# A change to a kernel

A Trainium2 kernel in Tile for eight cores. Each change is traced through the code before it is run; then its result is given, and at the end why.

## The inputs

From the reference program:

~~~python
kernel_name = 'mk_flamingo_gated_d1_seqx_r4_9298f4'
~~~

The reference program's inputs, by name, type and shape, before any split over the cores:

~~~text
x: bfloat16 [1, 2048, 256]
ctx_1024: bfloat16 [1, 1601, 256]
g_xattn: bfloat16 [1]
g_ffn: bfloat16 [1]
L0_xattn_Wq: bfloat16 [256, 256]
L0_xattn_bq: bfloat16 [256]
L0_xattn_Wk: bfloat16 [256, 256]
L0_xattn_bk: bfloat16 [256]
L0_xattn_Wv: bfloat16 [256, 256]
L0_xattn_bv: bfloat16 [256]
L0_xattn_Wo: bfloat16 [256, 256]
L0_xattn_bo: bfloat16 [256]
L0_ffn_router_weight: bfloat16 [8, 256]
L0_ffn_gate_up_proj: bfloat16 [8, 256, 256]
L0_ffn_down_proj: bfloat16 [8, 256, 128]
L0_ffn_shared_gate_w: bfloat16 [512, 256]
L0_ffn_shared_up_w: bfloat16 [512, 256]
L0_ffn_shared_down_w: bfloat16 [256, 512]
L0_ffn_shared_expert_gate_w: bfloat16 [1, 256]
~~~

## The kernel

This version passes the check below.

~~~python
import contextlib
import numpy as np
import concourse.bass as bass
import concourse.tile as tile
from concourse import mybir
from concourse.masks import make_identity
BF = mybir.dt.bfloat16
F32 = mybir.dt.float32
U32 = mybir.dt.uint32
ACT = mybir.ActivationFunctionType
ALU = mybir.AluOpType
ET = mybir.EngineType
NK = 1601
NKT = 13
H = 16
KCH = [(0, 256), (256, 768), (768, 1280), (1280, 1601)]
FILL0 = {
    1: [("k", 1, 0), ("k", 1, 1)],
    2: [("v", 0)],
    3: [("v", 1)],
    5: [("k", 2, 0)],
    7: [("k", 2, 1), ("v", 2)],
    9: [("v", 3)],
    11: [("k", 3, 0), ("v", 4)],
    12: [("q0",), ("wr",)],
    13: [("k", 3, 1)],
    14: [("kb",), ("q1", 0)],
    15: [("v", 5), ("q1", 1)],
    16: [("xa", 0)],
    17: [("vz",)],
    18: [("xx", 0)],
    19: [("late",)],
    20: [("xb", 0)],
    25: [("xa", 1), ("xx", 1)],
    29: [("xb", 1)],
}
COLS = {"k": 1024, "v": 1024, "q0": 256, "q1": 256, "late": 0, "wr": 32, "vz": 1024, "xa": 0, "xx": 0, "kb": 0, "xb": 272}
STEPS1 = {23: 1, 24: 1, 27: 1, 28: 1, 29: 1, 30: 1, 31: 1, 32: 1, 33: 1, 34: 1, 35: 1, 36: 1, 37: 1, 38: 1, 39: 1}
DEN_LO, DEN_HI = 1e-30, 1e30
SPLIT = 4
WARM_HEAD = (5, 1, 2)
WARM_COLS = 1350
WARM_O = {2: 1, 3: 1, 20: 1, 21: 2, 22: 1}
WARM_TAIL = (8, 2, 6, 0)
def input_shard_spec():
    return {"x": (None, ("core_a", "core_b", "hbm"), None)}
def kernel(tc, ins, outs):
    nc = tc.nc
    out = outs[0]
    x = ins["x"]
    ctx = ins["ctx_1024"]
    es = contextlib.ExitStack()
    with es:
        es.enter_context(tc.manual_schedule(engines={ET.Pool, ET.PE, ET.DVE, ET.Activation}))
        W = es.enter_context(tc.sbuf_pool(name="w", bufs=1))
        wk = es.enter_context(tc.sbuf_pool(name="wk", bufs=2))
        PP = es.enter_context(tc.sbuf_pool(name="pp", bufs=6))
        PO = es.enter_context(tc.psum_pool(name="po", bufs=2))
        ps_es = contextlib.ExitStack()
        PS = ps_es.enter_context(tc.psum_pool(name="ps", bufs=1))
        def wt(shape, dt, name):
            return W.tile(shape, dt, name=name)
        xs = wt([128, 2, 256], BF, "xs")
        nc.sync.dma_start(xs[:], x[0].rearrange("(t p) f -> p t f", p=128))
        wqk = wt([128, 2, 2, 256], BF, "wqk")
        nc.scalar.dma_start(wqk[:, 0], ins["L0_xattn_Wk"][:, :].rearrange("(a p) f -> p a f", p=128))
        nc.scalar.dma_start(wqk[:, 1], ins["L0_xattn_Wq"][:, :].rearrange("(a p) f -> p a f", p=128))
        WkT = wt([128, 2, 256], BF, "WkT")
        WqT = wt([128, 2, 256], BF, "WqT")
        WvT = wt([128, 2, 256], BF, "WvT")
        WoT = wt([128, 2, 272], BF, "WoT")
        ctxT = wt([128, 2, 1616], BF, "ctxT")
        WguT = wt([128, 2, 2048], BF, "WguT")
        WdT = wt([128, 1, 2048], BF, "WdT")
        WsgT = wt([128, 2, 512], BF, "WsgT")
        WsuT = wt([128, 2, 512], BF, "WsuT")
        WsdT = wt([128, 4, 256], BF, "WsdT")
        def tdma(dst, src):
            nc.sync.dma_start_transpose(dst, src)
        tdma(ctxT[:, :, 0:256], ctx[0, 0:256, :])
        tdma(ctxT[:, :, 256:768], ctx[0, 256:768, :])
        tdma(WvT[:], ins["L0_xattn_Wv"][:, :])
        tdma(ctxT[:, :, 768:1600], ctx[0, 768:1600, :])
        tdma(WoT[:, :, 0:256], ins["L0_xattn_Wo"][:, :])
        gu = ins["L0_ffn_gate_up_proj"][:, :, :].rearrange("e i h -> (e i) h")
        tdma(WsgT[:], ins["L0_ffn_shared_gate_w"][:, :])
        tdma(WsuT[:], ins["L0_ffn_shared_up_w"][:, :])
        tdma(WguT[:, :, 0:1024], gu[0:1024])
        tdma(WguT[:, :, 1024:2048], gu[1024:2048])
        tdma(WsdT[:], ins["L0_ffn_shared_down_w"][:, :])
        tdma(WdT[:], ins["L0_ffn_down_proj"][:, :, :].rearrange("e h i -> (e h) i"))
        zz = wt([128, 512], BF, "zz")
        nc.vector.memset(zz[:], 0.0)
        ones = wt([128, 1], BF, "ones")
        nc.vector.memset(ones[:], 1.0)
        nh = wt([128, 1], F32, "nh")
        nc.vector.memset(nh[:], -0.5)
        scr = wt([128, 2], F32, "scr")
        nc.scalar.activation(scr[:, 0:1], zz[:, 0:1], ACT.Exp)
        ident = wt([128, 128], BF, "ident")
        make_identity(nc, ident[:])
        iota = np.zeros((128, 20), np.float32)
        par = (np.arange(128) // 16) % 2
        iota[:, 0] = 0.25 * (par == 0)
        iota[:, 1] = 0.25 * (par == 1)
        iota[:, 2:10] = np.arange(8)[None, :]
        iota[:, 16:20] = np.arange(128)[:, None] // 32 == np.arange(4)[None, :]
        cst = wt([128, 20], F32, "cst")
        tab = nc.inline_tensor(iota)
        nc.gpsimd.dma_start(cst[:], tab[:])
        bcol = wt([128, 2, 2], BF, "bcol")
        nc.gpsimd.dma_start(bcol[:, 0, :], ins["L0_xattn_bk"][:].rearrange("(m p) -> p m", p=128))
        nc.gpsimd.dma_start(bcol[:, 1, :], ins["L0_xattn_bq"][:].rearrange("(m p) -> p m", p=128))
        gg = wt([128, 2], BF, "gg")
        nc.gpsimd.dma_start(gg[:, 0:1], ins["g_xattn"][:].partition_broadcast(128))
        def dummy(dst, n):
            nc.tensor.matmul(dst, zz[:, 0:128], zz[:, 0:n], start=True, stop=True)
        def rstd(dst, var):
            ve = wk.tile([128, 1], F32, name="ve")
            nc.vector.tensor_scalar(ve[:], var, 1e-5, None, ALU.add)
            nc.gpsimd.tensor_tensor(dst, ve[:], nh[:], ALU.pow)
        dS = PS.tile([128, 2, 512], F32, name="sB")
        for _ in range(WARM_HEAD[0]):
            dummy(dS[:, 0, :], 512)
        mv = wt([128, 2, 2], F32, "mv")
        rs = wt([128, 2], F32, "rs")
        for t in range(2):
            st = wk.tile([128, 6], F32, name="st")
            nc.vector.bn_stats(st[:], xs[:, t, :])
            nc.vector.bn_aggr(mv[:, t, :], st[:])
            rstd(rs[:, t:t + 1], mv[:, t, 1:2])
        def xnorm(t):
            xn = wk.tile([128, 256], BF, name="xn")
            nc.vector.tensor_scalar(xn[:], xs[:, t, :], mv[:, t, 0:1], rs[:, t:t + 1], ALU.subtract, ALU.mult)
            return xn
        for c in range(2):
            tp = PO.tile([128, 2, 128], BF, name="o")
            for a in range(2):
                nc.tensor.transpose(tp[:, a, :], wqk[:, 0, a, c * 128:(c + 1) * 128], ident[:])
            nc.scalar.copy(WkT[:, c, :].rearrange("p (a f) -> p a f", a=2), tp[:])
        bkq = wt([128, 2, 2], F32, "bkq")
        nc.gpsimd.tensor_copy(bkq[:], bcol[:])
        nc.gpsimd.dma_start(gg[:, 1:2], ins["g_ffn"][:].partition_broadcast(128))
        bvb = wt([128, 256], BF, "bvb")
        nc.gpsimd.dma_start(bvb[:], ins["L0_xattn_bv"][:].partition_broadcast(128))
        V = wt([128, NKT, H, 17], BF, "V")
        nc.gpsimd.memset(V[:, :, :, 16:17], 1.0)
        Vz = wt([128, H, 17], BF, "Vz")
        Vzv = Vz[:].rearrange("p (a j r) e -> p a j r e", j=2, r=2)
        vb = wt([128, H, 17], F32, "vb")
        nc.gpsimd.memset(Vz[:], 0.0)
        nc.gpsimd.memset(Vz[0:64].rearrange("p (a j r) e -> p a j r e", j=2, r=2)[:, :, 0, :, 16:17], 1.0)
        nc.gpsimd.memset(Vz[64:128].rearrange("p (a j r) e -> p a j r e", j=2, r=2)[:, :, 1, :, 16:17], 1.0)
        nc.gpsimd.memset(vb[:, :, 16:17], 1.0)
        kblk = wt([128, 2, 4], BF, "kblk")
        identf = wt([128, 128], F32, "identf")
        nc.gpsimd.tensor_copy(identf[:], ident[:])
        bob = wt([128, 256], BF, "bob")
        nc.gpsimd.dma_start(bob[:], ins["L0_xattn_bo"][:].partition_broadcast(128))
        wr = wt([16, 256], BF, "wr")
        nc.gpsimd.dma_start(wr[0:8, :], ins["L0_ffn_router_weight"][:, :])
        nc.gpsimd.dma_start(wr[8:9, :], ins["L0_ffn_shared_expert_gate_w"][:, :])
        nc.gpsimd.dma_start(
            ctxT[:, :, 1600:1601],
            ctx[0, 1600:1601, :].rearrange("o (c p) -> p c o", p=128),
        )
        ctxD = wt([128, 2, 2, 64], BF, "ctxD")
        nc.gpsimd.tensor_copy(ctxD[:], ctxT[:, :, 1536:1600].unsqueeze(2).to_broadcast([128, 2, 2, 64]))
        KT = wt([128, 2, 1664], BF, "KT")
        tg = wt([128, 2], F32, "tg")
        bvt = wt([128, 256], F32, "bvt")
        def kproj_mm(ch, m, dst=None):
            k0, k1 = KCH[ch]
            kp = PO.tile([128, 512], F32, name="o") if dst is None else dst
            for c in range(2):
                nc.tensor.matmul(kp[:, 0:k1 - k0], WkT[:, c, m * 128:(m + 1) * 128], ctxT[:, c, k0:k1],
                                 start=(c == 0), stop=(c == 1))
            return kp
        def kproj_ev(kp, ch, m, eng="v"):
            k0, k1 = KCH[ch]
            if eng == "v":
                nc.vector.tensor_scalar(KT[:, m, k0:k1], kp[:, 0:k1 - k0], bkq[:, 0, m:m + 1], None, ALU.add)
            else:
                nc.scalar.activation(KT[:, m, k0:k1], kp[:, 0:k1 - k0], ACT.Identity, bias=bkq[:, 0, m:m + 1])
        def vproj(i):
            kts = [kt for kt in (2 * i, 2 * i + 1) if kt < NKT]
            n = min(128, NK - kts[0] * 128)
            w = len(kts)
            vp = PO.tile([128, 2, 256], F32, name="o")
            for a, kt in enumerate(kts):
                for c in range(2):
                    nc.tensor.matmul(vp[0:n, a, :], ctxT[:, c, kt * 128:kt * 128 + n], WvT[:, c, :],
                                     start=(c == 0), stop=(c == 1))
            nc.vector.scalar_tensor_tensor(
                V[0:n, kts[0]:kts[0] + w, :, 0:16],
                vp[0:n, 0:w, :].rearrange("p a (h d) -> p a h d", d=16), tg[0:n, 0:1],
                bvt[0:n, :].rearrange("p (h d) -> p h d", d=16).unsqueeze(1).to_broadcast([n, w, 16, 16]),
                ALU.mult, ALU.add)
        def vlast():
            lp = PO.tile([128, 2, 256], F32, name="o")
            for a in range(2):
                for c in range(2):
                    sel = ctxD[:, c].rearrange("p a k -> p (a k)") if a == 0 else \
                        ctxT[:, c, 1600:1601].to_broadcast([128, 128])
                    nc.tensor.matmul(lp[:, a, :], sel, WvT[:, c, :], start=(c == 0), stop=(c == 1))
            for a in range(2):
                r = slice(64 * a, 64 * a + 64)
                v = "p (a j r d) -> p a j r d"
                for b in range(2):
                    nc.vector.scalar_tensor_tensor(
                        Vzv[r, :, a, b, 0:16], lp[r, 0, :].rearrange(v, j=2, r=2, d=16)[:, :, a, b], tg[r, 0:1],
                        bvt[r, :].rearrange(v, j=2, r=2, d=16)[:, :, a, b], ALU.mult, ALU.add)
            nc.vector.scalar_tensor_tensor(
                vb[:, :, 0:16], lp[:, 1, :].rearrange("p (h d) -> p h d", d=16), tg[:, 0:1],
                bvt[:].rearrange("p (h d) -> p h d", d=16), ALU.mult, ALU.add)
        xnT = wt([128, 2, 256], BF, "xnT")
        Qb = wt([128, 2, 2, 256], BF, "Qb")
        def q_in(t, xn):
            tp = PO.tile([128, 2, 128], BF, name="o")
            for c in range(2):
                nc.tensor.transpose(tp[:, c, :], xn[:, c * 128:(c + 1) * 128], ident[:])
            nc.vector.tensor_copy(xnT[:, :, t * 128:(t + 1) * 128], tp[:])
        def q_mm(t, m):
            qp = PO.tile([128, 128], F32, name="o")
            for c in range(2):
                nc.tensor.matmul(qp[:], WqT[:, c, m * 128:(m + 1) * 128], xnT[:, c, t * 128:(t + 1) * 128],
                                 start=(c == 0), stop=(c == 1))
            return qp
        def q_ev(qp, t, m):
            ts = slice(t * 128, (t + 1) * 128)
            nc.vector.scalar_tensor_tensor(
                Qb[:, m, :, ts], qp[:].unsqueeze(1).to_broadcast([128, 2, 128]), bkq[:, 1, m:m + 1],
                cst[:, 0:2].unsqueeze(2).to_broadcast([128, 2, 128]), ALU.add, ALU.mult)
        for _ in range(WARM_HEAD[1]):
            dummy(dS[:, 0, :], 512)
        tq = PS.tile([128, 4, 128], BF, name="pv")
        for c in range(2):
            for a in range(2):
                nc.tensor.transpose(tq[:, 2 * c + a, :], wqk[:, 1, a, c * 128:(c + 1) * 128], ident[:])
        nc.scalar.copy(WqT[:].rearrange("p c (a f) -> p (c a) f", a=2), tq[:])
        q_in(0, xnorm(0))
        kk = PS.tile([128, 3, 512], F32, name="sA")
        for m in range(2):
            kproj_mm(0, m, kk[:, m, :])
        for m in range(2):
            kproj_ev(kk[:, m, :], 0, m, "s")
        for m in range(2):
            q_ev(q_mm(0, m), 0, m)
        for _ in range(WARM_HEAD[2]):
            dummy(dS[:, 0, :], 512)
        xn1 = xnorm(1)
        qg = wt([128, 2], F32, "qg")
        nc.scalar.activation(tg[:, 0:1], gg[:, 0:1], ACT.Tanh)
        def gates():
            nc.vector.tensor_scalar(bvt[:], bvb[:], tg[:, 0:1], None, ALU.mult)
            nc.scalar.activation(tg[:, 1:2], gg[:, 1:2], ACT.Tanh)
            for i, v in enumerate((0.25, 0.5)):
                nc.gpsimd.tensor_scalar(qg[:, i:i + 1], tg[:, 1:2], v, None, ALU.mult)
        xb = wt([128, 2, 256], F32, "xb")
        xbc = wt([128, 256], F32, "xbc")
        wos = wt([128, 2], F32, "wos")
        mvb = wt([128, 2], F32, "mvb")
        wrT = wt([128, 2, 9], F32, "wrT")
        def run_fill(u):
            if u[0] == "v":
                vproj(u[1])
            elif u[0] == "vz":
                vlast()
            elif u[0] == "wr":
                wp = PO.tile([128, 2, 16], BF, name="o")
                for c in range(2):
                    nc.tensor.transpose(wp[:, c, 0:9], wr[0:9, c * 128:(c + 1) * 128], ident[0:9, 0:9])
                nc.vector.tensor_copy(wrT[:], wp[:, :, 0:9])
            elif u[0] == "kb":
                for m in range(2):
                    nc.vector.tensor_tensor(kblk[:, m, :], KT[:, m, 1600:1601].to_broadcast([128, 4]), cst[:, 16:20],
                                            ALU.mult)
            elif u[0] == "xx":
                extra_x(u[1])
            elif u[0] == "xa":
                extra_a(u[1])
            elif u[0] == "xb":
                extra_b(u[1])
            elif u[0] == "k":
                kproj_ev(kproj_mm(u[1], u[2]), u[1], u[2])
            elif u[0] == "q0":
                q_in(1, xn1)
            elif u[0] == "q1":
                q_ev(q_mm(1, u[1]), 1, u[1])
            else:
                for t in range(2):
                    nc.vector.scalar_tensor_tensor(xb[:, t, :], bob[:], tg[:, 0:1], xs[:, t, :], ALU.mult, ALU.add)
                st = wk.tile([128, 6], F32, name="st")
                nc.vector.bn_stats(st[:], xb[:, 1, :])
                nc.vector.bn_aggr(mvb[:], st[:])
                nc.vector.tensor_scalar(xbc[:], xb[:, 1, :], mvb[:, 0:1], None, ALU.subtract)
                nc.vector.reduce_sum(wos[:], WoT[:, :, 0:256], axis=mybir.AxisListType.X)
                nc.vector.tensor_scalar(WoT[:, :, 256:257], wos[:].unsqueeze(2), 1.0 / 256, None, ALU.mult)
        SZ = {"sA": 3, "sB": 2}
        def emit_s(t, tag, g):
            nb = len(g)
            S = PS.tile([128, SZ[tag], 512], F32, name=tag)
            for m in range(2):
                for b, (kt, j) in enumerate(g):
                    whole = kt < NKT - 1
                    for a in range(1 if whole else 2):
                        i = j if whole else 2 * j + a
                        p = slice(0, 128) if whole else slice(64 * a, 64 * a + 64)
                        r = slice(32 * i, 32 * i + 32)
                        nc.tensor.matmul(
                            S[p, b, m * 256:(m + 1) * 256].rearrange("p (r q) -> p r q", r=2),
                            KT[r, m, kt * 128:kt * 128 + (128 if whole else 64)],
                            Qb[r, m, :, t * 128:(t + 1) * 128], start=True, stop=True)
            P = PP.tile([128, 3, 512], BF, name="P")
            nc.scalar.activation(P[:, 0:nb, :], S[:, 0:nb, :], ACT.Exp)
            return P
        pvs = {}
        def emit_pv(t, g, P, first, last):
            if first:
                pvs[t] = PS.tile([128, 512], F32, name="pv")
            pv = pvs[t]
            pvm = pv[:, 0:272].rearrange("p (a j r e) -> p a j r e", j=2, r=2, e=17)
            k, tot = 0, 4 * len(g)
            for b, (kt, j) in enumerate(g):
                for c4 in range(4):
                    h = (c4 // 2) * 8 + 2 * j + (c4 % 2)
                    if kt < NKT - 1:
                        o, v = pv[:, h * 17:(h + 1) * 17], V[:, kt, h, :]
                    else:
                        o, v = pvm[:, (c4 // 2) * 2 + j, :, c4 % 2, :], Vzv[:, (c4 // 2) * 2 + j, :, c4 % 2, :]
                    nc.tensor.matmul(o, P[:, b, c4 * 128:(c4 + 1) * 128], v, start=(first and k == 0),
                                     stop=(last and k == tot - 1), skip_group_check=True)
                    k += 1
        exs, p16s = {}, {}
        def extra_a(t):
            lx = PO.tile([128, 2, 4, 2], F32, name="o")
            for m in range(2):
                for pr in range(2):
                    nc.tensor.matmul(lx[:, m, :, pr], Qb[:, m, pr, t * 128:(t + 1) * 128], kblk[:, m, :],
                                     start=True, stop=True)
            p16 = wk.tile([128, H], F32, name="p16")
            nc.scalar.activation(p16[:], lx[:].rearrange("p m j r -> p (m j r)"), ACT.Exp)
            p16s[t] = p16
        def extra_x(t):
            exs[t] = wk.tile([128, H, 17], BF, name="ex")
            nc.vector.tensor_tensor(exs[t][:], vb[:], p16s[t][:].unsqueeze(2).to_broadcast([128, H, 17]), ALU.mult)
        def extra_b(t):
            nc.tensor.matmul(pvs[t][:, 0:272], ident[:], exs[t][:].rearrange("p h e -> p (h e)"), start=False, stop=False,
                             skip_group_check=True)
        def warm_pv(t, k):
            for _ in range(k):
                nc.tensor.matmul(pvs[t][:, 272:512], zz[:, 0:128], zz[:, 0:240], start=False, stop=False,
                                 skip_group_check=True)
        mines = [wt([128, 256], BF, "mine0"), wt([128, 258], BF, "mine1")]
        cnt = wt([128, 2], F32, "cnt")
        def in_range(t, dn):
            ge = wk.tile([128, 16], F32, name="ge")
            nc.vector.tensor_scalar(ge[:], dn, DEN_LO, None, ALU.is_ge)
            ok = wk.tile([128, 16], F32, name="ok")
            nc.vector.scalar_tensor_tensor(ok[:], dn, DEN_HI, ge[:], ALU.is_le, ALU.mult)
            nc.vector.reduce_sum(cnt[:, t:t + 1], ok[:], axis=mybir.AxisListType.X)
        def ffn(pv, xbt, dst, tail, warm, t=None):
            sc = 1 if tail else 0
            pvv = pv[:, 0:272].rearrange("p (h e) -> p h e", e=17)
            den = wk.tile([128, 16], F32, name="den")
            rec = wk.tile([128, 16], F32, name="rec")
            nc.vector.reciprocal(rec[:], pvv[:, :, 16])
            att = wk.tile([128, 16, 16], F32, name="att")
            nc.vector.tensor_tensor(att[:], pvv[:, :, 0:16], rec[:].unsqueeze(2).to_broadcast([128, 16, 16]), ALU.mult)
            nc.vector.tensor_copy(den[:], pvv[:, :, 16])
            yield 0
            warm(0)
            af = att[:].rearrange("p h d -> p (h d)")
            tp = PO.tile([128, 2, 128], F32, name="o")
            for c in range(2):
                nc.tensor.transpose(tp[:, c, :], af[:, c * 128:(c + 1) * 128], identf[:])
            aH = wk.tile([128, 2, 128], BF, name="aH")
            aL = wk.tile([128, 2, 128], BF, name="aL")
            nc.vector.tensor_copy(aH[:], tp[:])
            nc.vector.tensor_tensor(aL[:], tp[:], aH[:], ALU.subtract)
            yield 256
            warm(1)
            wo = PO.tile([128, 256], F32, name="o")
            for k, a in enumerate((aH, aL)):
                for c in range(2):
                    nc.tensor.matmul(wo[:], a[:, c, :], WoT[:, c, 0:256], start=(k == 0 and c == 0),
                                     stop=(k == 1 and c == 1))
            x1 = wk.tile([128, 256], F32, name="x1")
            nc.vector.tensor_tensor(x1[:], wo[:], xbt, ALU.add)
            st = wk.tile([128, 6], F32, name="st")
            nc.vector.bn_stats(st[:], x1[:])
            mv2 = wk.tile([128, 2], F32, name="mv2")
            nc.vector.bn_aggr(mv2[:], st[:])
            rs2 = wk.tile([128, 1], F32, name="rs2")
            rstd(rs2[:], mv2[:, 1:2])
            xn2 = wk.tile([128, 256], BF, name="xn2")
            nc.vector.tensor_scalar(xn2[:], x1[:], mv2[:, 0:1], rs2[:], ALU.subtract, ALU.mult)
            xn2f = wk.tile([128, 256], F32, name="xn2f")
            nc.vector.tensor_scalar(xn2f[:], x1[:], mv2[:, 0:1], rs2[:], ALU.subtract, ALU.mult)
            yield 1024
            warm(2)
            tp2 = PO.tile([128, 2, 128], BF, name="o")
            for c in range(2):
                nc.tensor.transpose(tp2[:, c, :], xn2[:, c * 128:(c + 1) * 128], ident[:])
            xT = wk.tile([128, 2, 128], BF, name="xT")
            nc.vector.tensor_copy(xT[:], tp2[:])
            tp3 = PO.tile([128, 2, 128], F32, name="o")
            for c in range(2):
                nc.tensor.transpose(tp3[:, c, :], xn2f[:, c * 128:(c + 1) * 128], identf[:])
            xTf = wk.tile([128, 2, 128], F32, name="xTf")
            if tail:
                nc.scalar.copy(xTf[:], tp3[:])
            else:
                nc.vector.tensor_copy(xTf[:], tp3[:])
            if t is not None:
                in_range(t, den[:])
            yield 512
            actT = wk.tile([128, 12, 128], BF, name="actT")
            cwb = []
            wv = wk.tile([128, 1], F32, name="wv")
            x1s = wk.tile([128, 256], F32, name="x1s")
            lg = wk.tile([128, 2], F32, name="lg")
            mf = wk.tile([128, 2], F32, name="mf")
            th2 = wk.tile([128, 2], F32, name="th2")
            cwh = wk.tile([128, 8], BF, name="cwh")
            AB = wk.tile([128, 4, 8], F32, name="AB")
            def router_a():
                lp = PO.tile([128, 16], F32, name="o")
                for c in range(2):
                    nc.tensor.matmul(lp[:, 0:9], xTf[:, c, :], wrT[:, c, :], start=(c == 0), stop=(c == 1))
                mx = wk.tile([128, 8], F32, name="mx")
                mi = wk.tile([128, 8], U32, name="mi")
                nc.vector.max(mx[:], lp[:, 0:8])
                nc.vector.tensor_tensor(lg[:, 0:1], mx[:, 1:2], mx[:, 0:1], ALU.subtract)
                nc.vector.max_index(mi[:], mx[:], lp[:, 0:8])
                nc.vector.tensor_copy(lg[:, 1:2], lp[:, 8:9])
                nc.vector.tensor_copy(mf[:], mi[:, 0:2])
                nc.vector.tensor_tensor(AB[:, 0:2, :], cst[:, 2:10].unsqueeze(1).to_broadcast([128, 2, 8]),
                                        mf[:].unsqueeze(2).to_broadcast([128, 2, 8]), ALU.is_equal)
                nc.vector.tensor_tensor(AB[:, 2, :], AB[:, 0, :], AB[:, 1, :], ALU.add)
                nc.vector.tensor_tensor(AB[:, 3, :], AB[:, 1, :], AB[:, 0, :], ALU.subtract)
            def router_b():
                nc.scalar.activation(th2[:], lg[:, 0:2], ACT.Tanh, scale=0.5)
                nc.vector.scalar_tensor_tensor(cwh[:], AB[:, 3, :], th2[:, 0:1], AB[:, 2, :], ALU.mult, ALU.add)
                nc.vector.tensor_scalar(wv[:], th2[:, 1:2], 1.0, qg[:, sc:sc + 1], ALU.add, ALU.mult)
            def bcast(i):
                cb = PO.tile([128, 4, 128], F32, name="o")
                for k in range(4):
                    e = 4 * i + k
                    nc.tensor.matmul(cb[:, k, :], cwh[:, e:e + 1].to_broadcast([128, 128]), ident[:],
                                     start=True, stop=True)
                cwb.append(cb)
            def down(fs, ks, lo=0, hi=99):
                for n, k in enumerate(ks):
                    if not lo <= n < hi:
                        continue
                    rhs = WdT[:, 0, k * 256:(k + 1) * 256] if k < 8 else WsdT[:, k - 8, :]
                    nc.tensor.matmul(fs, actT[:, k, :], rhs, start=(n == 0), stop=(n == len(ks) - 1))
            if t is None:
                act = wk.tile([128, 12, 128], BF, name="act")
                def token_mm(w, o):
                    T = PO.tile([128, 512], F32, name="o")
                    for c in range(2):
                        nc.tensor.matmul(T[:], xT[:, c, :], w[:, c, o:o + 512], start=(c == 0), stop=(c == 1))
                    return T
                def glu(o, G, U, shp):
                    th = wk.tile([128, 512], BF, name="thx")
                    thv = th[:, 0:shp[0] * 128].rearrange("p (e f) -> p e f", f=128)
                    nc.scalar.activation(thv, G, ACT.Tanh, scale=0.5)
                    a = wk.tile([128, 4, 128], F32, name="a4")
                    nc.vector.scalar_tensor_tensor(a[:, 0:shp[0], :], thv, 1.0, G, ALU.add, ALU.mult)
                    nc.vector.tensor_tensor(o, a[:, 0:shp[0], :], U, ALU.mult)
                router_a()
                router_b()
                for p in range(4):
                    T = token_mm(WguT, p * 512)[:].rearrange("p (e g f) -> p e g f", e=2, g=2)
                    b2 = wk.tile([128, 2, 128], F32, name="b2")
                    glu(b2[:], T[:, :, 0, :], T[:, :, 1, :], (2,))
                    nc.vector.tensor_tensor(act[:, 2 * p:2 * p + 2, :], b2[:],
                                            cwh[:, 2 * p:2 * p + 2].unsqueeze(2).to_broadcast([128, 2, 128]), ALU.mult)
                G, U = token_mm(WsgT, 0), token_mm(WsuT, 0)
                glu(act[:, 8:12, :], G[:].rearrange("p (e f) -> p e f", f=128), U[:].rearrange("p (e f) -> p e f", f=128), (4,))
                for b in range(3):
                    T = PO.tile([128, 4, 128], BF, name="o")
                    for k in range(4):
                        nc.tensor.transpose(T[:, k, :], act[:, 4 * b + k, :], ident[:])
                    nc.vector.tensor_copy(actT[:, 4 * b:4 * b + 4, :], T[:])
                fs = PO.tile([128, 256], F32, name="o")
                down(fs[:], range(8, 12))
                nc.vector.scalar_tensor_tensor(x1s[:], fs[:], wv[:], x1[:], ALU.mult, ALU.add)
                fe = PO.tile([128, 256], F32, name="o")
                down(fe[:], range(8))
                nc.vector.scalar_tensor_tensor(dst, fe[:], qg[:, sc:sc + 1], x1s[:], ALU.mult, ALU.add)
            elif not tail:
                bx = wk.tile([128, 8, 128], F32, name="bx")
                def gu_unit(p):
                    T = PO.tile([128, 4, 128], F32, name="o")
                    if p < 4:
                        ws = [(WguT, (2 * p + i) * 256 + 128 * k) for k in range(2) for i in range(2)]
                    else:
                        ws = [(w, (p - 4) * 256 + 128 * i) for w in (WsgT, WsuT) for i in range(2)]
                    for s, (w, o) in enumerate(ws):
                        for c in range(2):
                            nc.tensor.matmul(T[:, s, :], w[:, c, o:o + 128], xT[:, c, :],
                                             start=(c == 0), stop=(c == 1))
                    a = wk.tile([128, 2, 128], F32, name="a")
                    th = wk.tile([128, 2, 128], BF, name="th")
                    nc.scalar.activation(th[:], T[:, 0:2, :], ACT.Tanh, scale=0.5)
                    nc.vector.scalar_tensor_tensor(a[:], th[:], 1.0, T[:, 0:2, :], ALU.add, ALU.mult)
                    o = actT[:, 2 * p:2 * p + 2, :] if p >= 4 else bx[:, 2 * p:2 * p + 2, :]
                    nc.vector.tensor_tensor(o, a[:], T[:, 2:4, :], ALU.mult)
                router_a()
                yield 128
                gu_unit(4)
                yield 1024
                router_b()
                gu_unit(5)
                yield 1024
                for p in range(4):
                    gu_unit(p)
                    yield 1024
                fs = PO.tile([128, 256], F32, name="o")
                down(fs[:], range(8, 12))
                nc.vector.scalar_tensor_tensor(x1s[:], fs[:], wv[:], x1[:], ALU.mult, ALU.add)
                yield 1024
                for i in range(2):
                    bcast(i)
                    nc.vector.tensor_tensor(actT[:, 4 * i:4 * i + 4, :], bx[:, 4 * i:4 * i + 4, :], cwb[i][:], ALU.mult)
                    yield 512
                fe = PO.tile([128, 256], F32, name="o")
                down(fe[:], range(8), 0, 4)
                yield 1024
                down(fe[:], range(8), 4, 8)
                nc.vector.scalar_tensor_tensor(dst, fe[:], qg[:, sc:sc + 1], x1s[:], ALU.mult, ALU.add)
        def tail_ffn(warm):
            pvv = pvs[1][:, 0:272].rearrange("p (h e) -> p h e", e=17)
            rec = wk.tile([128, 16], F32, name="rec")
            nc.vector.reciprocal(rec[:], pvv[:, :, 16])
            att = wk.tile([128, 16, 16], F32, name="att")
            for c in range(2):
                hs = slice(8 * c, 8 * c + 8)
                nc.vector.tensor_tensor(att[:, hs, :], pvv[:, hs, 0:16],
                                        rec[:, hs].unsqueeze(2).to_broadcast([128, 8, 16]), ALU.mult)
            den = wk.tile([128, 16], F32, name="den")
            nc.vector.tensor_copy(den[:], pvv[:, :, 16])
            yield
            warm(0)
            af = att[:].rearrange("p h d -> p (h d)")
            aH, aL, tps = [], [], []
            for c in range(2):
                tp = PO.tile([128, 128], F32, name="o")
                nc.tensor.transpose(tp[:], af[:, c * 128:(c + 1) * 128], identf[:])
                tps.append(tp)
                aH.append(wk.tile([128, 128], BF, name="aH%d" % c))
                aL.append(wk.tile([128, 128], BF, name="aL%d" % c))
            nc.vector.tensor_copy(aH[0][:], tps[0][:])
            nc.scalar.copy(aH[1][:], tps[1][:])
            for c in range(2):
                nc.vector.tensor_tensor(aL[c][:], tps[c][:], aH[c][:], ALU.subtract)
            warm(1)
            wo = PT.tile([128, 512], F32, name="g1")
            for k, (a, c) in enumerate(((aH, 0), (aL, 0), (aH, 1), (aL, 1))):
                nc.tensor.matmul(wo[:, 0:257], a[c][:], WoT[:, c, 0:257], start=(k == 0), stop=(k == 3))
            x1c = wk.tile([128, 256], F32, name="x1c")
            st = wk.tile([128, 2, 6], F32, name="st2")
            halves = [slice(0, 128), slice(128, 256)]
            for f in halves:
                nc.vector.scalar_tensor_tensor(x1c[:, f], wo[:, f], wo[:, 256:257], xbc[:, f], ALU.subtract, ALU.add)
            wo_m = wk.tile([128, 1], F32, name="wo_m")
            warm(2)
            xT = wk.tile([128, 2, 128], BF, name="xT")
            xTf = wk.tile([128, 2, 128], F32, name="xTf")
            xt = PT.tile([128, 2, 128], F32, name="g0")
            for c, f in enumerate(halves):
                xa = PT.tile([128, 128], F32, name="u%d" % (c + 1))
                nc.tensor.transpose(xa[:], x1c[:, f], identf[:])
                nc.tensor.transpose(xt[:, c, :], x1c[:, f], identf[:])
                nc.scalar.copy(xT[:, c, :], xa[:])
                nc.vector.bn_stats(st[:, c, :], x1c[:, f])
            nc.scalar.copy(wo_m[:], wo[:, 256:257])
            mv2 = wk.tile([128, 2], F32, name="mv2")
            nc.vector.bn_aggr(mv2[:], st[:])
            rs2 = wk.tile([128, 1], F32, name="rs2")
            rstd(rs2[:], mv2[:, 1:2])
            nc.vector.tensor_copy(xTf[:], xt[:])
            xh = wk.tile([128, 2, 256], BF, name="xh")
            nc.gpsimd.tensor_copy(xh[:, 0, :], x1c[:])
            warm(3)
            def token_mm(name, w, o):
                T = PT.tile([128, 512], F32, name=name)
                for c in range(2):
                    nc.tensor.matmul(T[:], xT[:, c, :], w[:, c, o:o + 512], start=(c == 0), stop=(c == 1))
                return T
            Gs = token_mm("g2", WsgT, 0)
            lp = PO.tile([128, 16], F32, name="o")
            for c in range(2):
                nc.tensor.matmul(lp[:, 0:9], xTf[:, c, :], wrT[:, c, :], start=(c == 0), stop=(c == 1))
            Ts = [token_mm(n, WguT, p * 512) for p, n in enumerate(("g0", "u0"))]
            rsh = wk.tile([128, 1], F32, name="rsh")
            nc.gpsimd.tensor_scalar(rsh[:], rs2[:], 0.5, None, ALU.mult)
            rq = wk.tile([128, 1], F32, name="rq")
            nc.gpsimd.tensor_tensor(rq[:], rs2[:], qg[:, 1:2], ALU.mult)
            xm = wk.tile([128, 1], F32, name="xm")
            nc.gpsimd.tensor_tensor(xm[:], wo_m[:], mvb[:, 0:1], ALU.add)
            nc.gpsimd.tensor_tensor(xh[:, 1, :], x1c[:], xh[:, 0, :], ALU.subtract)
            in_range(1, den[:])
            Us = token_mm("u2", WsuT, 0)
            a_s = wk.tile([128, 512], F32, name="a_s")
            nc.scalar.activation(a_s[:], Gs[:], ACT.Silu, scale=rs2[:])
            a_e = []
            def gate(p):
                a = wk.tile([128, 2, 128], F32, name="a_e%d" % p)
                nc.scalar.activation(a[:], Ts[p][:].rearrange("p (e g f) -> p e g f", e=2, g=2)[:, :, 0, :], ACT.Silu,
                                     scale=rs2[:])
                a_e.append(a)
            mx = wk.tile([128, 8], F32, name="mx")
            mi = wk.tile([128, 8], U32, name="mi")
            lg = wk.tile([128, 2], F32, name="lg")
            th2 = wk.tile([128, 2], F32, name="th2")
            nc.vector.max(mx[:], lp[:, 0:8])
            nc.vector.tensor_copy(lg[:, 1:2], lp[:, 8:9])
            nc.vector.tensor_tensor(lg[:, 0:1], mx[:, 1:2], mx[:, 0:1], ALU.subtract)
            nc.scalar.activation(th2[:], lg[:], ACT.Tanh, scale=rsh[:])
            nc.vector.max_index(mi[:], mx[:], lp[:, 0:8])
            AB = wk.tile([128, 2, 8], F32, name="ABt")
            nc.vector.tensor_tensor(AB[:], cst[:, 2:10].unsqueeze(1).to_broadcast([128, 2, 8]),
                                    mi[:, 0:2].unsqueeze(2).to_broadcast([128, 2, 8]), ALU.is_equal)
            nc.vector.tensor_scalar(AB[:], AB[:], rq[:], None, ALU.mult)
            nb = wk.tile([128, 1], BF, name="nb")
            nc.vector.tensor_scalar(nb[:], cnt[:, 0:1], cnt[:, 1:2], -2.0 * H, ALU.add, ALU.add)
            sd = wk.tile([128, 2, 8], F32, name="sdt")
            nc.vector.tensor_tensor(sd[:, 0, :], AB[:, 0, :], AB[:, 1, :], ALU.add)
            nc.vector.tensor_tensor(sd[:, 1, :], AB[:, 1, :], AB[:, 0, :], ALU.subtract)
            cw = wk.tile([128, 8], F32, name="cwt")
            nc.vector.scalar_tensor_tensor(cw[:], sd[:, 1, :], th2[:, 0:1], sd[:, 0, :], ALU.mult, ALU.add)
            vw = wk.tile([128, 1], F32, name="vw")
            nc.gpsimd.tensor_scalar(vw[:], th2[:, 1:2], rq[:], rq[:], ALU.mult, ALU.add)
            nbp = PO.tile([128, 2], F32, name="o")
            nc.tensor.matmul(nbp[:, 0:1], ones[:, 0:1].to_broadcast([128, 128]), nb[:], start=True, stop=True)
            Ts.append(token_mm("g1", WguT, 1024))
            gate(0)
            gate(1)
            act = wk.tile([128, 12, 128], BF, name="act")
            actT = wk.tile([128, 12, 128], BF, name="actT")
            fes = [PT.tile([128, 512], F32, name="g2")]
            def flip(ks, eng, bank=None):
                T = PO.tile([128, 4, 128], BF, name="o") if bank is None else PT.tile([128, 4, 128], BF, name=bank)
                for i, k in enumerate(ks):
                    nc.tensor.transpose(T[:, i, :], act[:, k, :], ident[:])
                n = len(ks)
                if eng == "v":
                    nc.vector.tensor_copy(actT[:, ks[0]:ks[0] + n, :], T[:, 0:n, :])
                else:
                    nc.scalar.copy(actT[:, ks[0]:ks[0] + n, :], T[:, 0:n, :])
            def down(ks, last=False):
                for k in ks:
                    rhs = WdT[:, 0, k * 256:(k + 1) * 256] if k < 8 else WsdT[:, k - 8, :]
                    for h, fe in enumerate(fes):
                        nc.tensor.matmul(fe[:, 0:128], actT[:, k, :], rhs[:, h * 128:(h + 1) * 128], start=False,
                                         stop=(last and k == ks[-1]))
            def up(p):
                for e in (2 * p, 2 * p + 1):
                    o = (e % 2) * 256 + 128
                    nc.vector.scalar_tensor_tensor(act[:, e, :], Ts[p][:, o:o + 128], cw[:, e:e + 1],
                                                   a_e[p][:, e % 2, :], ALU.mult, ALU.mult)
            up(0)
            def up_a(p):
                ac = wk.tile([128, 2, 128], F32, name="ac%d" % p)
                nc.gpsimd.tensor_tensor(ac[:], a_e[p][:], cw[:, 2 * p:2 * p + 2].unsqueeze(2).to_broadcast([128, 2, 128]),
                                        ALU.mult)
                return ac
            def up_b(p, ac):
                nc.vector.tensor_tensor(act[:, 2 * p:2 * p + 2, :],
                                        Ts[p][:].rearrange("p (e g f) -> p e g f", e=2, g=2)[:, :, 1, :], ac[:], ALU.mult)
            ac1 = up_a(1)
            nc.scalar.copy(mines[1][:, 256:258], nbp[:, 0:1].to_broadcast([128, 2]))
            nc.vector.scalar_tensor_tensor(act[:, 8:12, :].rearrange("p e f -> p (e f)"), Us[:], vw[:], a_s[:],
                                           ALU.mult, ALU.mult)
            gate(2)
            ac2 = up_a(2)
            Ts.append(token_mm("u1", WguT, 1536))
            gate(3)
            flip(range(0, 2), "s")
            fes.append(PT.tile([128, 512], F32, name="g0"))
            for k in range(2):
                for h, fe in enumerate(fes):
                    nc.tensor.matmul(fe[:, 0:128], ident[:], xh[:, k, h * 128:(h + 1) * 128], start=(k == 0), stop=False)
            up_b(1, ac1)
            flip(range(8, 12), "s")
            flip(range(2, 4), "s")
            up_b(2, ac2)
            up(3)
            down(range(0, 2))
            flip(range(4, 6), "s", "u0")
            down(range(8, 12))
            flip(range(6, 8), "v", "u2")
            down(range(2, 4))
            down(range(4, 6))
            down(range(6, 8), True)
            nc.vector.tensor_scalar(mines[1][:, 0:128], fes[0][:, 0:128], xm[:], None, ALU.add)
            nc.scalar.activation(mines[1][:, 128:256], fes[1][:, 0:128], ACT.Identity, bias=xm[:])
        def send(t, src, dst, w, parts=1):
            f = src.shape[1]
            q = 128 // parts
            rows = [slice(i * q, i * q + q) for i in reversed(range(parts))]
            got = [wt([128, 8, f], BF, "every%s_%d" % (t, i)) for i in range(parts)]
            with tc.collective(replica_groups=[list(range(8))], shared_outs=[g[r] for g, r in zip(got, rows)],
                               sems=parts) as cc:
                incs = [cc.remote_dma_broadcast_einops(g[r], src[r], remote_sem=sem, repeat="R p f -> S p R f")
                        for g, r, sem in zip(got, rows, cc.sems)]
                for g, r, sem, inc in zip(got, rows, cc.sems, incs):
                    cc.wait_inc(sem, inc, acquire=[g[r]])
            for g, r in zip(got, rows):
                nc.sync.dma_start(dst[r], g[r, :, 0:w])
            return got[-1]
        orow = out[0].rearrange("(r t p) f -> t p r f", p=128, t=2)
        def attend_safe(qs, kx, vx):
            S = PX.tile([128, 2048], F32, name="sx")
            for k0 in range(0, NK, 512):
                k1 = min(k0 + 512, NK)
                nc.tensor.matmul(S[:, k0:k1], qs[:], kx[:, k0:k1], start=True, stop=True)
            nmx = wk.tile([128, 1], F32, name="nmx")
            nc.vector.reduce_max(nmx[:], S[:, 0:NK], axis=mybir.AxisListType.X, negate=True)
            Pq = wk.tile([128, 1664], BF, name="Pq")
            nc.scalar.activation(Pq[:, 0:NK], S[:, 0:NK], ACT.Exp, bias=nmx[:])
            Pk = wk.tile([128, NKT, 128], BF, name="Pk")
            for a, b in ((0, 8), (8, 12), (12, 13)):
                T = PX.tile([128, 8, 128], BF, name="tx")
                n = min(128, NK - a * 128)
                for kt in range(a, b):
                    nc.tensor.transpose(T[0:n, kt - a, :], Pq[:, kt * 128:kt * 128 + n], ident[:])
                nc.vector.tensor_copy(Pk[0:n, a:b, :], T[0:n, 0:b - a, :])
            pv = PX.tile([128, 17], F32, name="pvx")
            for kt in range(NKT):
                n = min(128, NK - kt * 128)
                nc.tensor.matmul(pv[:], Pk[0:n, kt, :], vx[0:n, kt, :], start=(kt == 0), stop=(kt == NKT - 1))
            return pv
        units = [(kt, j) for kt in range(NKT - 1) for j in range(4)] + [(NKT - 1, 0), (NKT - 1, 1)]
        seq = []
        for t in range(2):
            for k in range(10):
                seq += [(t, "sA", units[5 * k:5 * k + 3]), (t, "sB", units[5 * k + 3:5 * k + 5])]
        n0, n = 20, 40
        Ps = {}
        st8 = {"gen": None, "steps": 0, "pv": 0}
        def pv_step():
            i = st8["pv"]
            t, tag, g = seq[i]
            emit_pv(t, g, Ps[i], i in (0, n0), i in (n0 - 1, n - 1))
            st8["pv"] += 1
            if i == n0 - 1:
                st8["gen"] = ffn(pvs[0], xb[:, 0, :], mines[0][:], False, lambda k: None, 0)
                next(st8["gen"])
        def advance(k):
            cols = 0
            for _ in range(k):
                if st8["gen"] is None:
                    break
                try:
                    cols += next(st8["gen"])
                except StopIteration:
                    st8["gen"] = None
                    send(0, mines[0], orow[0], 256)
                    cols += 1024
            return cols
        for i, (t, tag, g) in enumerate(seq):
            Ps[i] = emit_s(t, tag, g)
            if i == 2:
                gates()
            if tag == "sA":
                cols = 0
            if (tag == "sB" and i >= 5) or i in (4, n0):
                lim = i - 2 if i != 4 else 1
                while st8["pv"] <= lim:
                    pv_step()
            for u in FILL0.get(i, []):
                run_fill(u)
                k = COLS[u[0]]
                if u[0] == "k" and u[1] == 3:
                    k = 642
                cols += k
            cols += advance(STEPS1.get(i, 0))
            if i in WARM_O:
                wo = PO.tile([128, 512], F32, name="o")
                for _ in range(WARM_O[i]):
                    dummy(wo[:], 512)
                    cols += 512
            if tag == "sB" and 5 <= i and i != n0 + 1:
                warm_pv(seq[st8["pv"] - 1][0], min(9, -(-max(0, WARM_COLS - cols) // 240)))
        while st8["pv"] < n:
            pv_step()
        nc.scalar.activation(scr[:, 1:2], Ps[n - 1][:, 0, 0:1], ACT.Silu)
        while st8["gen"] is not None:
            advance(1)
        warm_t = []
        def warm(k):
            if not warm_t:
                warm_t.append(PT.tile([128, 512], F32, name="u0"))
            for _ in range(WARM_TAIL[k]):
                dummy(warm_t[0][:, 0:128], 128)
        tail = tail_ffn(warm)
        next(tail)
        ps_es.close()
        pt_es = contextlib.ExitStack()
        PT = pt_es.enter_context(tc.psum_pool(name="pt", bufs=1, reuse_waits="tile"))
        for _ in tail:
            pass
        every1 = send(1, mines[1], orow[1], 256, SPLIT)
        tot = wt([1, 1], F32, "tot")
        nc.vector.reduce_sum(tot[:], every1[0:1, :, 256:257], axis=mybir.AxisListType.XY)
        bad = wt([1, 1], mybir.dt.int32, "bad")
        nc.vector.tensor_scalar(bad[:], tot[:], 0.0, None, ALU.not_equal)
        pt_es.close()
        flag = nc.values_load(bad[0:1, 0:1], min_val=0, max_val=1)
        with tc.If(flag > 0, preferred_fallthrough_block=False):
            with tc.psum_pool(name="px", bufs=1) as PX:
                vproj(NKT // 2)
                both = wt([128, 2, 256], BF, "both")
                acc = wt([128, 2, 2, 4, 2, 17], F32, "acc")
                Vv = V[:].rearrange("p k (m j r) e -> p k m j r e", m=2, r=2)
                with tc.For_i(0, 2) as m:
                    kx = wk.tile([128, 1664], BF, name="kx")
                    nc.vector.tensor_copy(kx[:, 0:NK], KT[:, bass.ds(m, 1), 0:NK].rearrange("p o k -> p (o k)"))
                    with tc.For_i(0, 2) as r:
                        with tc.For_i(0, 4) as j:
                            hm = wk.tile([128, 1], F32, name="hm")
                            nc.vector.tensor_copy(hm[:], cst[:, bass.ds(j + 16, 1)])
                            vx = wk.tile([128, NKT, 17], BF, name="vx")
                            for n, a, b in ((128, 0, 12), (NK - 1536, 12, 13)):
                                nc.vector.tensor_copy(
                                    vx[0:n, a:b, :],
                                    Vv[0:n, a:b, bass.ds(m, 1), bass.ds(j, 1), bass.ds(r, 1), :]
                                    .rearrange("p k o w u e -> p k (o w u e)"))
                            with tc.For_i(0, 2) as t:
                                qs = wk.tile([128, 128], BF, name="qs")
                                nc.vector.tensor_scalar(
                                    qs[:], Qb[:, bass.ds(m, 1), bass.ds(r, 1), bass.ds(t * 128, 128)]
                                    .rearrange("p o u q -> p (o u q)"), hm[:], None, ALU.mult)
                                pvx = attend_safe(qs, kx, vx)
                                nc.vector.tensor_copy(
                                    acc[:, bass.ds(t, 1), bass.ds(m, 1), bass.ds(j, 1), bass.ds(r, 1), :]
                                    .rearrange("p o u j w e -> p (o u j w e)"), pvx[:])
                with tc.For_i(0, 2) as t:
                    at = wk.tile([128, 272], F32, name="at")
                    nc.vector.tensor_copy(at[:], acc[:, bass.ds(t, 1)].rearrange("p o m j r e -> p (o m j r e)"))
                    xbt = wk.tile([128, 256], F32, name="xbt")
                    nc.vector.tensor_copy(xbt[:], xb[:, bass.ds(t, 1), :].rearrange("p o f -> p (o f)"))
                    mt = wk.tile([128, 256], BF, name="mt")
                    for _ in ffn(at, xbt[:], mt[:], False, lambda k: None):
                        pass
                    nc.vector.tensor_copy(both[:, bass.ds(t, 1), :].rearrange("p o f -> p (o f)"), mt[:])
                send(2, both[:].rearrange("p t f -> p (t f)"), out[0].rearrange("(r t p) f -> p r t f", p=128, t=2), 512)
~~~

## The check

Each version is built for the chip and then run in the instruction-level simulator with its race detector on. The run must end, and the outputs must be finite and agree with the reference within bounds. A version can fail by a data race, a semaphore race, a deadlock, NaN or inf, wrong values, a read of memory that it has not written, or a refusal by the build. The simulator fills memory that was never written with NaN and refuses most reads of bytes that still belong to an earlier tile. Tile gives a tile its slot at its first write; tiles of one tag take their slots in the order in which the code first writes them, while other ready work may be reordered; a deadlock over slots is found when the kernel is built.

## Change 1, to the kernel above

~~~diff
--- before.py
+++ after.py
@@ -581,7 +581,7 @@
             mv2 = wk.tile([128, 2], F32, name="mv2")
             nc.vector.bn_aggr(mv2[:], st[:])
             rs2 = wk.tile([128, 1], F32, name="rs2")
-            rstd(rs2[:], mv2[:, 1:2])
+            nc.gpsimd.tensor_scalar(rs2[:], mv2[:, 1:2], 1e-5, -0.5, ALU.add, ALU.pow)
             nc.vector.tensor_copy(xTf[:], xt[:])
             xh = wk.tile([128, 2, 256], BF, name="xh")
             nc.gpsimd.tensor_copy(xh[:, 0, :], x1c[:])
@@ -643,15 +643,14 @@
             act = wk.tile([128, 12, 128], BF, name="act")
             actT = wk.tile([128, 12, 128], BF, name="actT")
             fes = [PT.tile([128, 512], F32, name="g2")]
-            def flip(ks, eng, bank=None):
+            def flip(ks, bank=None):
                 T = PO.tile([128, 4, 128], BF, name="o") if bank is None else PT.tile([128, 4, 128], BF, name=bank)
                 for i, k in enumerate(ks):
                     nc.tensor.transpose(T[:, i, :], act[:, k, :], ident[:])
-                n = len(ks)
-                if eng == "v":
-                    nc.vector.tensor_copy(actT[:, ks[0]:ks[0] + n, :], T[:, 0:n, :])
-                else:
-                    nc.scalar.copy(actT[:, ks[0]:ks[0] + n, :], T[:, 0:n, :])
+                def ev(a, b, eng):
+                    copy = nc.vector.tensor_copy if eng == "v" else nc.scalar.copy
+                    copy(actT[:, ks[a]:ks[a] + b - a, :], T[:, a:b, :])
+                return ev
             def down(ks, last=False):
                 for k in ks:
                     rhs = WdT[:, 0, k * 256:(k + 1) * 256] if k < 8 else WsdT[:, k - 8, :]
@@ -663,6 +662,8 @@
                     o = (e % 2) * 256 + 128
                     nc.vector.scalar_tensor_tensor(act[:, e, :], Ts[p][:, o:o + 128], cw[:, e:e + 1],
                                                    a_e[p][:, e % 2, :], ALU.mult, ALU.mult)
+            nc.vector.scalar_tensor_tensor(act[:, 8:12, :].rearrange("p e f -> p (e f)"), Us[:], vw[:], a_s[:],
+                                           ALU.mult, ALU.mult)
             up(0)
             def up_a(p):
                 ac = wk.tile([128, 2, 128], F32, name="ac%d" % p)
@@ -674,29 +675,32 @@
                                         Ts[p][:].rearrange("p (e g f) -> p e g f", e=2, g=2)[:, :, 1, :], ac[:], ALU.mult)
             ac1 = up_a(1)
             nc.scalar.copy(mines[1][:, 256:258], nbp[:, 0:1].to_broadcast([128, 2]))
-            nc.vector.scalar_tensor_tensor(act[:, 8:12, :].rearrange("p e f -> p (e f)"), Us[:], vw[:], a_s[:],
-                                           ALU.mult, ALU.mult)
             gate(2)
             ac2 = up_a(2)
             Ts.append(token_mm("u1", WguT, 1536))
             gate(3)
-            flip(range(0, 2), "s")
-            fes.append(PT.tile([128, 512], F32, name="g0"))
+            ev_s = flip(range(8, 12))
+            fes.append(PT.tile([128, 512], F32, name="u2"))
             for k in range(2):
                 for h, fe in enumerate(fes):
                     nc.tensor.matmul(fe[:, 0:128], ident[:], xh[:, k, h * 128:(h + 1) * 128], start=(k == 0), stop=False)
+            ev_s(0, 2, "s")
+            ev_s(2, 4, "s")
+            flip(range(0, 2))(0, 2, "s")
             up_b(1, ac1)
-            flip(range(8, 12), "s")
-            flip(range(2, 4), "s")
+            flip(range(2, 4), "g0")(0, 2, "s")
+            up(3)
             up_b(2, ac2)
-            up(3)
+            down(range(8, 10))
+            down(range(10, 12))
+            f3 = flip(range(6, 8), "u0")
             down(range(0, 2))
-            flip(range(4, 6), "s", "u0")
-            down(range(8, 12))
-            flip(range(6, 8), "v", "u2")
+            f2 = flip(range(4, 6))
+            f3(0, 2, "s")
+            f2(0, 2, "v")
             down(range(2, 4))
-            down(range(4, 6))
-            down(range(6, 8), True)
+            down(range(6, 8))
+            down(range(4, 6), True)
             nc.vector.tensor_scalar(mines[1][:, 0:128], fes[0][:, 0:128], xm[:], None, ALU.add)
             nc.scalar.activation(mines[1][:, 128:256], fes[1][:, 0:128], ACT.Identity, bias=xm[:])
         def send(t, src, dst, w, parts=1):
~~~

### Trace

1. Hunks in the diff's order.
   - Tail statistics: `rstd(rs2[:], mv2[:, 1:2])`, a DVE add into `ve` and a Pool `pow` against `nh`, becomes one Pool `tensor_scalar` with add 1e-5, then pow -0.5.
   - `flip` now emits only the transposes and returns `ev(a, b, eng)`. It touches tag "o" or a PT bank, and `actT`.
   - The DVE write of `act[:, 8:12]` moves ahead of `up(0)`.
   - Final sequence: `fes[1]` moves from bank g0 to u2. Blocks 2-3 flip into g0, 6-7 into u0, 4-5 into "o". `up(3)` precedes `up_b(2)`. The `down` calls are reordered.

2. Who writes what the new Pool instruction reads? `nc.vector.bn_aggr(mv2[:], st[:])` on DVE writes `mv2` first, a dependence Tile turns into a wait. `rs2` is then read by Pool (`rsh`, `rq`) and by ACT (`scale=rs2[:]`), all later in the text. Operands are [128,1] F32 in SBUF, so Pool touches no PSUM. The value is (var + 1e-5)^-0.5, as before. The base is at least 1e-5, so no NaN arises.

3. Does Pool accept `pow` as the second op of a `tensor_scalar` with immediates? The passing code runs `pow` on Pool as `tensor_tensor`, runs immediate scalars on Pool (`nc.gpsimd.tensor_scalar(rsh[:], rs2[:], 0.5, ...)`), and runs a two-op Pool `tensor_scalar` for `vw`. The exact combination is new. The Trainium skill does not say whether it is allowed. No printed line forbids it, so a residual build risk remains.

4. Index arithmetic of `ev`. For `ks=range(8,12)`, `ev_s(0,2)` writes `actT[:, 8:10]` from `T[:, 0:2]`. `ev_s(2,4)` has `ks[2]=10` and writes `actT[:, 10:12]` from `T[:, 2:4]`. For two-block flips, `(0,2)` writes `ks[0]:ks[0]+2` from `T[:, 0:2]`, for example 6:8. Shapes agree at [128,2,128]. The unwritten `T[:, 2:4]` of a two-block flip is never read.

5. Bank conflict while evacuating `T_s` in halves? All four transposes are written before either copy, so no PE write to that tile follows the first copy. Both copies are on ACT, in queue order. The PE identity matmuls between them go to g2 and u2. Tile orders PE's writes against ACT's read of the same bank, so this closes.

6. PT occupants, by tag.
   - g0: `xt`, `Ts[0]`, then blocks 2-3.
   - g1: `wo`, `Ts[2]`.
   - g2: `Gs`, `fes[0]`.
   - u0: the warm tile, `Ts[1]`, blocks 6-7.
   - u1: `xa`, `Ts[3]`.
   - u2: `xa`, `Us`, `fes[1]`.

   Six banks plus two for "o" make eight, the same as before. A BF [128,4,128] tile is 1024 bytes and fits.

7. Could PE block on `fes[1]` in u2? It needs `Us` released. Its only reader is the moved DVE instruction using `Us`, `vw`, `a_s`. `vw` is Pool, from `th2` and `rq`; `th2` is ACT, from `lg` and `rsh`; `a_s` is ACT, from `Gs`. The PE inputs behind all of these (`Gs`, `lp`, `Us`) were issued long before. The preceding PE work, `Ts[3]` into u1, only needs `xa` copied by ACT. `T_s` itself needs `act[:, 8:12]`, from the same DVE instruction. No cycle.

8. Could the DVE move stall something ACT needs? The moved instruction now stands before `up(0)`, but `cw` is already computed above it. Gates 0 to 3 on ACT wait for `Ts` and `rs2` only. ACT then runs `ev_s` twice, the 0-1 copy, the 2-3 copy and the 6-7 copy.

9. PE order against DVE and ACT after that.
   - Blocks 0-1 into "o" need `up(0)` and the slot of `nbp`, whose reader `nc.scalar.copy(mines[1][:, 256:258], ...)` comes before gate 2 on ACT.
   - Blocks 2-3 into g0 need `Ts[0]` free (gate 0 and `up(0)`) and `up_b(1)`, which needs `ac1` from Pool. Pool's `ac1` needs `a_e[1]` and `cw`, both earlier.
   - `down(8..12)` needs `ev_s`, ahead on ACT.
   - Blocks 6-7 into u0 need `Ts[1]` free (gate 1, `up_b(1)`) and `up(3)`, which needs `Ts[3]` and gate 3. Both are issued before these flips.
   - Blocks 4-5 into "o" need the `T_s` slot, freed by both ACT copies, and `up_b(2)` with `ac2`.

   On DVE, `f2(0,2,"v")` follows `up_b(2)`. On ACT, `f3` follows the 2-3 copy. Every wait points to an earlier item, with no deadlock.

10. "o" rotation: `tps[0]`, `tps[1]`, `lp`, `nbp`, `T_s`, `T_01`, `T_45`. `T_s` takes `lp`'s slot, whose last reader `max_index` is earlier on DVE. First writes follow the written order, so this closes.

11. Accumulation flags. For k=0 the identity matmuls carry `start=True` on both `fes`, each in its own bank; k=1 carries False. By the Trainium skill's PSUM page, `first_mm` clears only its own 2 KiB bank over the quadrants written. Intervening transposes go to g0, u0 and "o", never g2 or u2, so the partial sums survive. Down visits 8,9,10,11,0,1,2,3,6,7,4,5: all twelve once. `stop` falls at k=5 for both. Reordering changes only fp32 rounding.

12. Does each `down` find its `actT` written in text order? 8-11 after `ev_s`; 0-1 and 2-3 after their ACT copies; 6-7 after `f3`; 4-5 after `f2`. Yes. The final DVE and ACT reads use g2 and u2, different banks.

13. `ve` loses one use; its remaining uses stay paired with their Pool readers. `nh` is still used by the other `rstd` calls. The fallback path after the `If` is untouched, and `pt_es.close()` frees the same tags.

14. Weighing: the riskiest changed bank access is `fes[1]` in u2, closed by `Us` having its sole reader before the first write. The only open point is the Pool add-pow form. The forecast is a pass, with a build refusal as the main alternative.

Verdict before the run: it passes the check (chance of passing: 84 in 100).

### Result

The version was refused by the build.

~~~text
AssertionError: tensor_scalar on nc.gpsimd: op0=add and op1=pow must each be one of bypass, add, subtract, mult, max, min, is_equal, is_gt, is_ge, is_le, is_lt, the Pool engine's TENSOR_SCALAR op set (neuron-cc: NCC_IXCG966 "Instruction engine check failed (Pool)"; a bit-vector op pair is a Vector-engine-only form there, NCC_IBIR766). not_equal and the bit-vector ops run on nc.vector.tensor_scalar; divide, pow, mod and abs_max on neither engine's tensor_scalar
~~~

## Trying a fix

Step 3 of the trace left this point open as a residual build risk. The message's op0=add and op1=pow are the `ALU.add, ALU.pow` of the new `nc.gpsimd.tensor_scalar(rs2[:], mv2[:, 1:2], 1e-5, -0.5, ...)`; pow is outside the Pool op set, and on neither engine's tensor_scalar. The printed `rstd` computes the same value in accepted forms.

~~~diff
--- before.py
+++ after.py
@@ -582,5 +582,5 @@
             nc.vector.bn_aggr(mv2[:], st[:])
             rs2 = wk.tile([128, 1], F32, name="rs2")
-            nc.gpsimd.tensor_scalar(rs2[:], mv2[:, 1:2], 1e-5, -0.5, ALU.add, ALU.pow)
+            rstd(rs2[:], mv2[:, 1:2])
             nc.vector.tensor_copy(xTf[:], xt[:])
             xh = wk.tile([128, 2, 256], BF, name="xh")
~~~

`rstd` adds 1e-5 on DVE and applies `pow` by a Pool tensor_tensor against `nh`, both accepted in the passing kernel, so the refusal goes. The pool space for `ve` is already counted by its other uses. The reordered flips and downs stay and have not yet been built: the main risk is a slot deadlock among g0, u0, u2 and "o", though the recount of waits in the trace finds no cycle. Chance of passing: 88 in 100.

The patched version passed the check.

The pass confirms that the fused `pow` line was the only fault the check found; nothing ran on a chip. The patch cures the fault for the check. It gives up the one-instruction tail `rs2` and returns the add to DVE, while keeping the split `flip`, the move of `fes[1]` to u2 and the new `down` order. Those hunks passed together and were not tested one by one. No other printed `tensor_scalar` uses `pow`.

## Why change 1 failed

Legality belongs to the pair of instruction and engine, not to the ALU op alone. The list comes from the build's message. Before the change, `rstd` kept to it: the Vector `tensor_scalar` carried only `ALU.add`, and the power ran as `nc.gpsimd.tensor_tensor(dst, ve[:], nh[:], ALU.pow)`, with the exponent read from `nh`. Shapes, dtypes and memory play no part.

On a chip. The build refuses this version, so no program exists and nothing reaches a chip.

The trace in hindsight. Step 3 stood on the right line and asked the right question. The `vw` form it leaned on uses `ALU.mult, ALU.add`, and every other Pool `tensor_scalar` in the kernel before the change uses `mult`, so none of them supports `pow`. "No printed line forbids it" was treated as near-permission.

The printed hint was `rstd` itself: it keeps a [128,1] constant `nh` of -0.5 and a scratch `ve`, where a single `tensor_scalar` would do if `pow` were accepted. That is evidence, not proof; the op list appears only in the message. Step 14 then ranked `fes[1]` in u2 as the riskiest bank access and still forecast a pass.

Step 5 misplaces the identity matmuls: the code writes them before both `ev_s` copies, not between them. They still go to g2 and u2, so its conclusion is unchanged. The refused build showed nothing about the reordered tail; the patched version keeps it and passes.

To carry over. When a change fuses two instructions into one `tensor_scalar`, check each ALU op against the set that the engine accepts for that instruction; the same op in a `tensor_tensor` on that engine does not show it is legal. A constant tensor kept only to feed `pow` is a reason to suspect the fused form.
